# A change to a kernel

A Trainium2 kernel in raw Bass. Each change is traced through the code before it is run; then its result is given, and at the end why.

## The inputs

From the reference program:

~~~python
kernel_name = 'mk_decoder_preln_d1_seqx_r2_e27f69'
~~~

The reference program's inputs, by name, type and shape:

~~~text
x: float32 [2, 2048, 512]
ctx_768: float32 [2, 77, 384]
L0_attn_Wq: float32 [512, 512]
L0_attn_Wk: float32 [512, 512]
L0_attn_Wv: float32 [512, 512]
L0_attn_Wo_w: float32 [512, 512]
L0_attn_Wo_b: float32 [512]
L0_attn_span_w: float32 [512, 16]
L0_attn_span_b: float32 [16]
L0_xattn_Wq: float32 [512, 1024]
L0_xattn_Wk: float32 [384, 1024]
L0_xattn_Wv: float32 [384, 1024]
L0_xattn_Wout: float32 [1024, 512]
L0_xattn_bout: float32 [512]
L0_ffn_slot_query: float32 [1, 16, 512]
L0_ffn_d_Wq: float32 [512, 512]
L0_ffn_d_Wk: float32 [512, 512]
L0_ffn_d_Wv: float32 [512, 512]
L0_ffn_d_Wo: float32 [512, 512]
L0_ffn_d_bq: float32 [512]
L0_ffn_d_bk: float32 [512]
L0_ffn_d_bv: float32 [512]
L0_ffn_d_bo: float32 [512]
L0_ffn_c_Wq: float32 [512, 512]
L0_ffn_c_Wk: float32 [512, 512]
L0_ffn_c_Wv: float32 [512, 512]
L0_ffn_c_Wo: float32 [512, 512]
L0_ffn_c_bq: float32 [512]
L0_ffn_c_bk: float32 [512]
L0_ffn_c_bv: float32 [512]
L0_ffn_c_bo: float32 [512]
L0_ffn_e_ln_g: float32 [16, 512]
L0_ffn_e_ln_b: float32 [16, 512]
L0_ffn_e_W1: float32 [16, 512, 2048]
L0_ffn_e_b1: float32 [16, 2048]
L0_ffn_e_Wg: float32 [16, 512, 2048]
L0_ffn_e_bg: float32 [16, 2048]
L0_ffn_e_W2: float32 [16, 2048, 512]
L0_ffn_e_b2: float32 [16, 512]
~~~

## The kernel

This version passes the check below. Parts that the changes do not touch are left out, as marked.

~~~python
from contextlib import ExitStack
import concourse.bass as bass
from concourse import mybir
F32 = mybir.dt.float32
F32R = mybir.dt.float32r
BF16 = mybir.dt.bfloat16
I32 = mybir.dt.int32
ALU = mybir.AluOpType
ACT = mybir.ActivationFunctionType
AX = mybir.AxisListType
P = 128
B, T, D = 2, 2048, 512
KD = D // P
BLK = 512
NT = BLK // P
NBLK = B * T // BLK
BPB = T // BLK
EPS = 1e-5
HG, HPG, DH = 4, 4, 32
H = HG * HPG
# ... lines 21 to 24 left out
def identity(pool, tile, zeroed, ready):
    pool.memset(tile[:, :], 0.0).then_inc(zeroed, 1)
    pool.wait_ge(zeroed, 1)
    pool.affine_select(out=tile[:, :], in_=tile[:, :], compare_op=ALU.not_equal, fill=1.0,
                       base=0, pattern=[[-1, P]], channel_multiplier=1).then_inc(ready, 1)
# ... lines 30 to 45 left out
assert sum(len(at) for at in UNITS_AFTER.values()) == EARLY
# ... lines 47 to 51 left out
def project_self_attention(nc, sem, x, Wq, Wk, Wv, span_w, span_b, q_hi, q_lo, k_hi, k_lo, v_sc, z_sc,
# ... lines 53 to 56 left out
    with ExitStack() as ctx:
        sb = lambda name, shape, dt: ctx.enter_context(nc.sbuf_tensor(name, shape, dt))
        ps = lambda name, shape, dt: ctx.enter_context(nc.psum_tensor(name, shape, dt))
# ... lines 60 to 83 left out
        zeroed = sem("A_zeroed")
        ident_ready = sem("A_ident_ready")
# ... lines 86 to 109 left out
        made = sem("A_made")
# ... lines 111 to 121 left out
        def _(sp):
# ... lines 123 to 130 left out
            def transfers(i, final):
                for u in range(2):
# ... lines 133 to 149 left out
                    for n, (dst_hi, dst_lo) in enumerate(((q_hi, q_lo), (k_hi, k_lo))):
                        sp.wait_ge(lo_ready, (blk + 1) * LOS + (n + 1) * KD)
                        carry(sp, sp_carried)
                        at = slice(n * KD, (n + 1) * KD)
# ... lines 154 to 393 left out
def self_attention(nc, sem, q_hi, q_lo, k_hi, k_lo, v_sc, z_sc, a_sc, ident, identb, later_k, later_q, kh, qh, mx, mm_early):
    ITS = B * HG
    ROWS = HPG * NT
    with ExitStack() as ctx:
        sb = lambda name, shape, dt: ctx.enter_context(nc.sbuf_tensor(name, shape, dt))
        ps = lambda name, shape, dt: ctx.enter_context(nc.psum_tensor(name, shape, dt))
        ones = sb("B_ones", [P, DH], F32)
# ... lines 401 to 420 left out
        made = sem("B_made")
# ... lines 422 to 441 left out
        mixed = sem("B_mixed")
# ... lines 443 to 558 left out
        def _(dve):
# ... lines 560 to 599 left out
            def invert(it, qb, half):
                dve.wait_ge(den_out, it * BPB + qb + 2)
                at = slice(half * BLK // 2, (half + 1) * BLK // 2)
# ... lines 603 to 701 left out
        def _(pe):
# ... lines 703 to 741 left out
            def mix(it, f):
                w0 = width(f)
                qb, kb = FLAT[f]
                first, final = kb == 0, kb == NT * (qb + 1) - 1
                if kb == NT * qb:
                    pe.wait_ge(v_loaded[qb], 16 * (it + 1))
                if first:
                    pe.wait_ge(den_out, it * BPB + qb + 1)
                pe.wait_ge(exp_ready, it * HPG * STEPS + HPG * (f + 1) + SBANKS)
                for h in range(HPG):
                    cols = slice(h * DH, (h + 1) * DH)
                    nc.tensor.matmul(pD[cols, w0:], tiny[:, :], e[:, f % SLOTS_E, h, w0:],
                                     start=first, stop=False, tile_position=(0, h * DH))
                pe.wait_ge(masked, it * STEPS + f + 1)
                pe.wait_ge(masked_last, it * STEPS + f + 1)
                for h in range(HPG):
                    cols = slice(h * DH, (h + 1) * DH)
                    nc.tensor.matmul(pD[cols, w0:], ones[:, :], em[:, f % SLOTS_EM, h, w0:],
                                     start=False, stop=final, tile_position=(0, h * DH))
                if first:
                    pe.wait_ge(num_out, it * BPB + qb + 1)
                for h in range(HPG):
                    cols = slice(h * DH, (h + 1) * DH)
                    last = nc.tensor.matmul(pN[cols, w0:], v[:, kb, cols], em[:, f % SLOTS_EM, h, w0:],
                                            start=first, stop=final, tile_position=(0, h * DH))
                last.then_inc(mixed, 1)
# ... lines 768 to 791 left out
XH, XDH = 8, 128
CL, CD = 77, 384
KC = CD // P
KEYS = B * CL
# ... lines 796 to 802 left out
NS = 16
HS = H * NS
MS = HS // P
TILES = B * T // P
# ... lines 807 to 817 left out
def fold_weights(nc, sem, spare, ctx768, Wq, Wk, Wv, Wout, bout, slot_query, d_Wq, d_Wk, d_bq, d_bk,
                 wkx_hi, wkx_lo, vwo_hi, vwo_lo, dqk, dqb, early, wo_parts, x, a_sc, Wo, Wo_b, bias_loaded, tile_loaded, aT_loaded):
    with ExitStack() as ctx:
        sb = lambda name, shape, dt: ctx.enter_context(nc.sbuf_tensor(name, shape, dt))
# ... lines 822 to 826 left out
        ident = sb("W_ident", [P, P], F32)
# ... lines 828 to 830 left out
        sq, bo = early[0:NS, 6 * D:7 * D], early[0:1, 7 * D:8 * D]
# ... lines 832 to 841 left out
        vT = sb("W_vT", [P, XH, KEYS], F32)
# ... lines 843 to 847 left out
        bank = [ctx.enter_context(nc.psum_tensor(f"W_bank{n}", [P, BLK], F32)) for n in range(8)]
        zeroed = sem("W_zeroed")
        ident_ready = sem("W_ident_ready")
# ... lines 851 to 857 left out
        made = sem("W_made")
# ... lines 859 to 873 left out
        nth = {name: n for n, name in enumerate(names)}
        split = [name for name in names if name[0] in ("wkx", "vw")]
# ... lines 876 to 881 left out
        def split_halves(name):
            o = bank[nth[name] % 8]
            if name[0] == "wkx":
                _, k, g = name
                h0, h1 = GROUPS[g]
                at = slice(h0 * KEYS, h1 * KEYS)
# ... lines 888 to 971 left out
        def _(pe):
            def into(name):
                n = nth[name]
                if n >= 8:
                    wait_taken(pe, names[n - 8])
                return bank[n % 8]
# ... lines 978 to 1012 left out
            for t in range(XT):
# ... lines 1014 to 1016 left out
                else:
                    for j in range(HPG):
                        h = (t - XH) * HPG + j
                        last = nc.tensor.matmul(o[j * DH:(j + 1) * DH, :], vtail[:, h, :], wo[:, h, :], start=True, stop=(h > 0),
                                                tile_position=(0, j * DH))
# ... lines 1022 to 1058 left out
LAG_B, LAG_C, LAG_D = 1, 2, 3
def ticks(eng, body):
# ... lines 1061 to 1065 left out
            body(i, j, lambda t: True)
    for n in range(TILES, TILES + LAG_D):
# ... lines 1068 to 1079 stand in the diff
        room = spare.rearrange("p m t -> p (m t)")
        take = lambda n, size: room[:, n * D:n * D + size]
        wob, xin, aT = rooms_in(spare)
# ... lines 1083 to 1088 left out
        heads = small[:, 20:20 + 3 * XH].rearrange("p (n h) -> p n h", h=XH)
        nmx, total = heads[:, 0, :], heads[:, 1:3, :]
# ... lines 1091 to 1097 left out
        pA = ps("C_pA", [P, BLK], F32)
# ... lines 1099 to 1104 left out
        zeroed = sem("C_zeroed")
        ident_ready = sem("C_ident_ready")
# ... lines 1107 to 1127 left out
        xT_lo_ready = sem("C_xT_lo_ready")
        out_ready = sem("C_out_ready")
# ... lines 1130 to 1135 stand in the diff
        TP = [range(k, min(k + NT, XT)) for k in range(0, XT, NT)]
        NP = len(TP)
# ... lines 1138 to 1140 left out
        def _(sp):
            def load_at(i, j):
                load_token_tile(sp, xin, aT, x, a_sc, tile_loaded, aT_loaded, i % NBLK, j)
            def tick(i, j, valid):
# ... lines 1145 to 1152 left out
                if valid(c):
                    sp.wait_ge(xn_ready[1], c + 1)
                    sp.dma_start(x2_sc[c], x2[:, j % 2, :]).then_inc(stored[j % 2], 16)
                    sp.dma_start(xn_sc[c], xn3[:, j % 2, :]).then_inc(stored[j % 2], 16)
                if valid(d):
                    s = (j + 1) % 2
                    sp.wait_ge(xT_ready[1], d + 1)
                    sp.dma_start(xT_sc[d], xn3T[:, s, :, :]).then_inc(storedT[s], 16)
# ... lines 1161 to 1164 left out
            for j in range(NT):
                sp.wait_ge(tile_loaded[j], 16 * (NBLK + (j < 2)))
            for j in range(2):
                sp.wait_ge(aT_loaded[j], 16 * (TILES // 2 + 1))
# ... lines 1169 to 1174 stand in the diff
            pool.memset(tails[:, 0, 0:1], 1.0).then_inc(zeroed, 1)
            pool.wait_ge(zeroed, 4)
            pool.wait_ge(bias_loaded, 16)
# ... lines 1178 to 1180 left out
            def tick(i, j, valid):
                n = NT * i + j
                a, b, c = n, n - LAG_B, n - LAG_C
                if valid(a):
                    pool.wait_ge(tile_loaded[j], 16 * (i + 1))
# ... lines 1186 to 1200 left out
        def _(dve):
# ... lines 1202 to 1213 left out
            def probT_low(c, j, g):
# ... lines 1215 to 1217 left out
                at = slice(TP[g][0], TP[g][-1] + 1)
                nc.vector.tensor_tensor(probT_lo[:, j % 2, at, :], turned_prob(j, g),
                                        probT_hi[:, j % 2, at, :].bitcast(F32), ALU.subtract).then_inc(probT_lo_ready, 1)
            def split_outputs(t, j):
                dve.wait_ge(aT_rounded, t + 1)
                nc.vector.tensor_tensor(aT_lo[:, :, :], aT[:, j % 2, :, :], aT_hi[:, :, :].bitcast(F32),
# ... lines 1224 to 1230 stand in the diff
                    dve.wait_ge(score_ready, b + 1)
                    for g, (h0, h1) in enumerate(GROUPS):
                        last = nc.vector.tensor_reduce(nmx[:, h0:h1], pS[:, g, 0:(h1 - h0) * KEYS].rearrange("p (h c) -> p h c", c=KEYS),
                                                       AX.X, ALU.max)
# ... lines 1235 to 1240 left out
                if valid(a):
                    dve.wait_ge(projected, a + 1)
                    dve.wait_ge(xb_ready, a + 1)
                    nc.vector.tensor_tensor(xin[:, j, :], pA[:, :], xin[:, j, :], ALU.add).then_inc(x1_ready, 1)
                    dve.wait_ge(x1_ready, a + 1)
                    layer_norm(0, a, xin[:, j, :], xn2[:, :], lambda: at_least(dve, turned[0], a))
                if valid(b):
                    s = (j + 1) % 2
                    dve.wait_ge(exp_ready, b + 1)
                    at_least(dve, prob_ready, b)
# ... lines 1251 to 1256 stand in the diff
                    nc.vector.tensor_tensor(xn2T_lo[:, j % 2, :, :], pX[:, :].rearrange("p (k q) -> p k q", k=KD),
                                            xn2T_hi[:, j % 2, :, :].bitcast(F32), ALU.subtract).then_inc(xT_lo_ready, 1)
                if valid(a + 1) and valid(a):
                    split_outputs(a + 1, j + 1)
                if valid(c):
# ... lines 1262 to 1265 left out
                    nc.vector.tensor_tensor(x2[:, s, :], pO[:, :], xin[:, (j + NT - LAG_C) % NT, :], ALU.add).then_inc(x2_ready, 1)
# ... lines 1267 to 1270 left out
        def _(act):
            def probT_out(c, j, g):
# ... lines 1273 to 1275 left out
                at = slice(TP[g][0], TP[g][-1] + 1)
# ... lines 1277 to 1319 left out
        def _(pe):
# ... lines 1321 to 1342 left out
            def tick(i, j, valid):
# ... lines 1344 to 1358 left out
                if valid(a):
# ... lines 1360 to 1365 stand in the diff
                                                    stop=(g == HG - 1 and part == 2))
                    last.then_inc(projected, 1)
                if valid(d):
                    pe.wait_ge(xn_ready[1], d + 1)
                    pe.wait_ge(xT_lo_ready, upto(d + LAG_D))
# ... lines 1371 to 1375 left out
                if valid(d):
                    pe.wait_ge(xT_ready[1], d + 1)
                    pe.wait_ge(x1_ready, upto(d + LAG_D + 1))
# ... lines 1379 to 1390 left out
F = 2048
CF = F // BLK
R = B * NS
PIECES = 2 * KD + CF
DT = B * T // NS
DTT = DT // P
def load_expert(eng, ring, loaded, e, W1, Wg, W2, pieces):
    for n in pieces:
# ... lines 1399 to 1402 left out
        else:
            c = n - 2 * KD
            src = W2[e, c * BLK:(c + 1) * BLK, :].rearrange("(p j) n -> p (j n)", p=P)
            dst = ring[:, n, :]
        eng.dma_start(dst, src).then_inc(loaded[n], 16)
# ... lines 1408 to 1423 stand in the diff
        diag = sb("D_diag", [P, B, HS], F32)
        total = sb("D_total", [P, B, HS], F32)
        sinv = sb("D_sinv", [P, B, MS], F32)
        un = sb("D_un", [P, B, MS, D], F32)
        uT = sb("D_uT", [P, KD, H, B, NS], F32)
# ... lines 1429 to 1434 left out
        oaT = sb("D_oaT", [P, KD, R], F32)
# ... lines 1436 to 1440 left out
        brow = sb("D_brow", [NS * CF, 2, BLK], F32)
# ... lines 1442 to 1454 stand in the diff
        exp_ready = sem("D_exp_ready")
        total_ready = sem("D_total_ready")
        inv_ready = sem("D_inv_ready")
        made = sem("D_made")
        taken = sem("D_taken")
        mixed = sem("D_mixed")
        un_ready = sem("D_un_ready")
        step = sem("D_step")
        var_ready = sem("D_var_ready")
# ... lines 1464 to 1470 stand in the diff
            def tokens(n):
                sp.dma_start(xn[:, n % 2, :, :], xn_sc[n * CH:(n + 1) * CH].rearrange("t p d -> p t d")).then_inc(xn_loaded[n % 2], 16)
            tokens(0)
            tokens(1)
            for n, src in enumerate((b1, bg)):
                sp.dma_start(brow[:, n, :], src.rearrange("e (c f) -> (e c) f", c=CF)).then_inc(bias_loaded, 16)
# ... lines 1477 to 1482 left out
            sp.dma_start(wv[:, :, :], Wv.rearrange("(k p) n -> p k n", p=P)).then_inc(weights_loaded, 16)
            sp.dma_start(wo[:, :, :], Wo.rearrange("(k p) n -> p k n", p=P)).then_inc(weights_loaded, 16)
            ahead = PIECES - (CHUNKS - 2)
            load_expert(sp, ring, piece_loaded, 0, W1, Wg, W2, range(ahead))
            for n in range(2, CHUNKS):
                sp.wait_ge(mixed, n - 1)
                tokens(n)
                load_expert(sp, ring, piece_loaded, 0, W1, Wg, W2, [ahead + n - 2])
            sp.wait_ge(mixed, CHUNKS)
            sp.wait_ge(total_ready, B)
            load_second(sp, second, second_loaded, W1, range(KD - 1))
            sp.wait_ge(made, nth["out"] + 1)
# ... lines 1495 to 1504 stand in the diff
            nc.gpsimd.tensor_tensor(rstd[:, :], vare[:, :], power[0:R, :], ALU.pow).then_inc(rstd_ready, 1)
        @block.scalar
        def _(act):
            for n in range(CHUNKS):
# ... lines 1509 to 1513 left out
        def _(dve):
# ... lines 1515 to 1524 stand in the diff
                                        AX.X, ALU.max).then_inc(taken, 1)
                dve.wait_ge(taken, nth[("maxT", b)] + 1)
                nc.vector.tensor_tensor(top[:, b, :], smax[:, b, :], dqb[:, :], ALU.add).then_inc(max_step, 1)
                dve.wait_ge(max_step, 2 * b + 1)
                nc.vector.tensor_tensor(shift[:, b, :], dqb[:, :], top[:, b, :], ALU.subtract).then_inc(max_step, 1)
# ... lines 1530 to 1533 left out
            def shift_scores(b):
                row = bank[nth[("row", b)] % 4][:, 0:HS]
                dve.wait_ge(made, nth[("row", b)] + 1)
                for ch in range(NCH):
                    t = s[:, b, ch * CH:(ch + 1) * CH, :]
                    last = nc.vector.tensor_tensor(t, t, row.unsqueeze(1).broadcast_to([P, CH, HS]), ALU.add)
# ... lines 1540 to 1550 stand in the diff
                dve.wait_ge(made, nth[("bT", n)] + 1)
                nc.vector.tensor_copy(bT[:, n, :, :, :].rearrange("p e j c -> p j e c"),
                                      bank[nth[("bT", n)] % 4][:, 0:NT * NS * CF].rearrange("p (j e c) -> p j e c", j=NT, e=NS)
                                      ).then_inc(taken, 1)
# ... lines 1555 to 1569 stand in the diff
            dve.wait_ge(rows_loaded, 16 * 8)
# ... lines 1571 to 1577 stand in the diff
            nc.vector.bn_stats(stats[:, :], o[:, :]).then_inc(step, 1)
# ... lines 1579 to 1590 left out
        def _(pe):
            def into(name):
                n = nth[name]
                if n >= 4:
                    pe.wait_ge(taken, n - 3)
                return bank[n % 4]
            def mix(n):
                b, ch = divmod(n, NCH)
                pe.wait_ge(xn_loaded[n % 2], 16 * (n // 2 + 1))
                pe.wait_ge(exp_ready, n + 1)
                for t in range(CH):
                    for m in range(MS):
                        last = nc.tensor.matmul(pU[b * MS + m][:, :], s[:, b, ch * CH + t, m * P:(m + 1) * P], xn[:, n % 2, t, :],
# ... lines 1604 to 1610 stand in the diff
                last.then_inc(made, 1)
# ... lines 1612 to 1618 stand in the diff
            rows_of_shifts(1)
            pe.wait_ge(bias_loaded, 32)
            for n in range(2):
                out = into(("bT", n))
                rows = NS * CF
                for j in range(NT):
# ... lines 1625 to 1646 stand in the diff
            for h in range(H):
                for k in range(KD):
                    last = nc.tensor.matmul(out[0:R, h * DH:(h + 1) * DH], uT[:, k, h, :, :].rearrange("p b s -> p (b s)"),
                                            wv[:, k, h * DH:(h + 1) * DH], start=(k == 0), stop=(k == KD - 1))
            last.then_inc(made, 1)
            pe.wait_ge(taken, nth["heads"] + 1)
# ... lines 1653 to 1656 left out
            pe.wait_ge(taken, nth["oaT"] + 1)
# ... lines 1658 to 1667 left out
def combine_room(ring):
    weights = [ring[:, n, :].rearrange("p (k n) -> p k n", k=KD) for n in range(3)]
    tiles = ring[:, 3, :].rearrange("p (s n) -> p s n", n=D)
# ... lines 1671 to 1682 stand in the diff
        base = sb("E_base", [R, D], F32)
# ... lines 1684 to 1692 left out
        vT = sb("E_vT", [P, CF * NT, B, NS], F32)
# ... lines 1694 to 1696 left out
        pY = ps("E_pY", [P, BLK], F32)
        pQ = ps("E_pQ", [P, 2, 2, DT], F32)
# ... lines 1699 to 1705 stand in the diff
        q_made = sem("E_q_made")
# ... lines 1707 to 1713 left out
        v_clear = sem("E_v_clear")
# ... lines 1715 to 1721 left out
        def _(sp):
# ... lines 1723 to 1739 left out
            weights, tiles, bo, bias = combine_room(ring)
            sp.wait_ge(inner_made, 2 * NS - 1)
            for dst, src in zip(weights, (c_Wk, c_Wv, c_Wo)):
                sp.dma_start(dst, src.rearrange("(k p) n -> p k n", p=P)).then_inc(operands_loaded, 16)
            sp.wait_ge(inner_made, 2 * NS)
            for n, b in enumerate((c_bk, c_bv)):
                sp.dma_start(bias[:, n, :], b.rearrange("(g p) -> p g", p=P), allow_slow_non_contiguous=True).then_inc(operands_loaded, 16)
            sp.dma_start(bo, c_bo.partition_broadcast(P)).then_inc(operands_loaded, 16)
            for j in range(NT):
# ... lines 1749 to 1755 stand in the diff
            nc.gpsimd.tensor_tensor(base[:, :], o[:, :], rows[:, :], ALU.add).then_inc(zeroed, 1)
            with pool.Fori(1, NS) as e:
                pool.wait_ge(y_done, e)
                carry(pool, pool_carried)
# ... lines 1760 to 1766 stand in the diff
                for n in range(2):
                    last = nc.vector.tensor_tensor(
                        ug[:, n, :, :], pT[:, n, :].rearrange("p (q b s) -> p q b s", b=B, s=NS)[:, :, :, bass.ds(e, 1)].rearrange("p q b s -> p q (b s)"),
                        bT[:, n, :, :, :].rearrange("p e j c -> p (e j c)")[:, bass.ds(e * CF * NT, CF * NT)].unsqueeze(2).broadcast_to([P, CF * NT, B]),
# ... lines 1771 to 1775 left out
                nc.vector.reciprocal(sg[:, :, :, :], ex1[:, :, :, :]).then_inc(step, 1)
# ... lines 1777 to 1779 left out
                dve.wait_ge(v_clear, e + 1)
                nc.vector.tensor_tensor(vT[:, :, :, bass.ds(e, 1)].rearrange("p q b s -> p q (b s)"), si[:, 0, :, :], si[:, 1, :, :],
                                        ALU.mult).then_inc(v_ready, 1)
# ... lines 1783 to 1789 stand in the diff
            act.dma_start(cbq[:, :], c_bq.rearrange("(k p) -> p k", p=P), allow_slow_non_contiguous=True).then_inc(small_loaded, 16)
            act.dma_start(wq[:, :, :], c_Wq.rearrange("(k p) n -> p k n", p=P)).then_inc(small_loaded, 16)
            for u in range(2):
                act.dma_start(xq[:, u, :, :, :], xT_sc[u * DTT:(u + 1) * DTT].rearrange("t p k q -> p t k q")).then_inc(xq_loaded[u], 16)
# ... lines 1794 to 1800 left out
            with act.Fori(0, NS // 2) as i:
                for u in range(2):
# ... lines 1803 to 1811 left out
                    act.dma_start(xq[:, u, :, :, :], xT_sc[bass.ds((2 * i + 2 + u) % NS * DTT, DTT)].rearrange("t p k q -> p t k q")
                                  ).then_inc(xq_loaded[u], 16)
            for u in range(2):
# ... lines 1815 to 1826 stand in the diff
                    m = 2 * g + mm
# ... lines 1828 to 1831 left out
            def inner_products(e, n):
                at_least(pe, inner_taken, 2 * e)
                apart = n == 0 and isinstance(e, int) and e == 1
                if apart:
                    pe.wait_ge(second_loaded, 16 * KD)
                for k in range(KD):
                    piece = second[:, k, :] if apart else ring[:, n * KD + k, :]
                    if not apart:
                        pe.wait_ge(piece_loaded[n * KD + k], 16 * (e + (n == 1 or (isinstance(e, int) and e == 0))))
                    for c in range(CF):
                        last = nc.tensor.matmul(pI[c * R:(c + 1) * R, n, :], hT[:, k, :], piece[:, c * BLK:(c + 1) * BLK],
                                                start=(k == 0), stop=(k == KD - 1), tile_position=(0, c * R))
                last.then_inc(inner_made, 1)
            def pair(i):
                for u in range(2):
# ... lines 1847 to 1852 stand in the diff
                    at_least(pe, ug_ready, e)
# ... lines 1854 to 1861 left out
                    for c in range(CF):
                        pe.wait_ge(piece_loaded[2 * KD + c], 16 * (e + 1))
                    for j in range(NT):
                        for c in range(CF):
                            last = nc.tensor.matmul(pY[c * R:(c + 1) * R, :], vT[:, j * CF + c, :, :].rearrange("p b s -> p (b s)"),
                                                    ring[:, 2 * KD + c, j * D:(j + 1) * D], start=False, stop=False,
                                                    tile_position=(0, c * R), skip_group_check=True)
# ... lines 1869 to 1872 left out
            for c in range(CF):
                last = nc.tensor.matmul(pY[c * R:(c + 1) * R, :], zero[:, 0:R], zero[:, :], start=False, stop=True,
                                        tile_position=(0, c * R), skip_group_check=True)
            last.then_inc(y_done, 1)
            pe.wait_ge(y_copied, 1)
            pe.wait_ge(fold_ready, 1)
# ... lines 1879 to 1890 stand in the diff
        fold = sb("F_fold", [P, 2, R], F32)
# ... lines 1892 to 1898 left out
        total = sb("F_total", [P, H], F32)
# ... lines 1900 to 1906 left out
        pS = ps("F_pS", [P, 2, BLK], F32)
# ... lines 1908 to 1914 stand in the diff
        kv_made = sem("F_kv_made")
# ... lines 1916 to 1937 left out
        def _(sp):
            def load_at(t, j):
                sp.dma_start(x2[:, j, :], x2_sc[t]).then_inc(tile_loaded[j], 16)
# ... lines 1941 to 1951 left out
            for j in range(NT):
# ... lines 1953 to 1959 stand in the diff
            dve.wait_ge(o2_turned, 1)
# ... lines 1961 to 1967 stand in the diff
                for h in range(HPG):
                    rows = slice(h * DH, (h + 1) * DH)
# ... lines 1970 to 2010 left out
        def _(act):
# ... lines 2012 to 2033 left out
                                         ).then_inc(probT_ready, 1)
# ... lines 2035 to 2041 stand in the diff
            pe.wait_ge(o2T_ready, 1)
            pe.wait_ge(operands_loaded, TAKEN)
# ... lines 2044 to 2093 left out
def decoder_layer(nc, names, args):
    a = dict(zip(names, args))
    out = args[-1]
    def phase(program, *operands):
        taken = []
        def sem(name):
            taken.append(nc.alloc_semaphore(name))
            return taken[-1]
        program(nc, sem, *operands)
        nc.clear_and_free_semaphores(taken)
        nc.all_engine_barrier()
    dram = lambda name, *shape: nc.dram_tensor(name, shape, F32, kind="Internal").ap()
    heads = (NBLK, HG, P, BLK)
# ... lines 2107 to 2109 left out
    a_sc = dram("a_sc", *heads)
    x2_sc = dram("x2_sc", TILES, P, D)
    xn_sc = dram("xn_sc", TILES, P, D)
    xT_sc = dram("xT_sc", TILES, P, KD, P)
    attn = lambda name: a["L0_attn_" + name]
    xattn = lambda name: a["L0_xattn_" + name]
    ffn = lambda name: a["L0_ffn_" + name]
    with ExitStack() as both:
        sb = lambda name, shape, dt: both.enter_context(nc.sbuf_tensor(name, shape, dt))
        ident = sb("ident", [P, P], F32)
# ... lines 2120 to 2122 left out
        with nc.sbuf_tensor("weights", [P, 2, KD, D], F32) as weights:
            pass
        kh, qh = [sb(name, [P, BPB, BLK], F32R) for name in ("kh", "qh")]
        phase(project_self_attention, a["x"], attn("Wq"), attn("Wk"), attn("Wv"), attn("span_w"), attn("span_b"),
                               q_hi, q_lo, k_hi, k_lo, v_sc, z_sc, weights, ident, *triangles, kh, qh, mx, mm_early)
        phase(self_attention, q_hi, q_lo, k_hi, k_lo, v_sc, z_sc, a_sc, ident, *triangles, kh, qh, mx, mm_early)
    with ExitStack() as ffn_memory:
# ... lines 2130 to 2135 stand in the diff
            dqk, small = slots[:, 0:KD * HS].rearrange("p (k n) -> p k n", k=KD), slots[:, KD * HS:]
            split = [folded.enter_context(nc.sbuf_tensor(name, shape, F32R))
                     for name, shape in (("wkx_hi", [P, KD, XK]), ("wkx_lo", [P, KD, XK]), ("vwo_hi", [P, XT, D]), ("vwo_lo", [P, XT, D]))]
            with nc.sbuf_tensor("early", [P, 2 * HG * D], F32) as early:
                pass
            wo_parts = folded.enter_context(nc.sbuf_tensor("wo_parts", [P, 2 * HG * D], F32R))
            bias_loaded = nc.alloc_semaphore("bias_loaded")
            token_tile_loaded = [nc.alloc_semaphore(f"token_tile_loaded{s}") for s in range(NT)]
            aT_loaded = [nc.alloc_semaphore(f"aT_loaded{s}") for s in range(2)]
# ... lines 2145 to 2151 stand in the diff
            sb = lambda name, shape: expert_memory.enter_context(nc.sbuf_tensor(name, shape, F32))
            ring = sb("ring", [P, PIECES, F])
            o = sb("o", [R, D])
            hT = sb("hT", [P, KD, R])
            bT = sb("bT", [P, 2, NS, NT, CF])
            piece_loaded = [nc.alloc_semaphore(f"piece_loaded{n}") for n in range(PIECES)]
# ... lines 2158 to 2170 stand in the diff
        "L0_attn_Wk",
        "L0_attn_Wv",
# ... lines 2173 to 2206 left out
def kernel(**inputs):
# ... lines 2208 to 2213 left out
    for name in _INS:
        a = _np.ascontiguousarray(inputs[name])
        arrays[f"in_{name}_dram"] = a
        args.append(nc.dram_tensor(f"in_{name}_dram", a.shape, _mybir.dt.from_np(a.dtype), kind="ExternalInput").ap())
    args.append(nc.dram_tensor("out_0_dram", (2, 2048, 512), _mybir.dt.float32, kind="ExternalOutput").ap())
# ... lines 2219 to 2221 left out
~~~

## The check

Each version is built for the chip and then run in the instruction-level simulator with its race detector on. The run must end, and the outputs must be finite and agree with the reference within bounds. A version can fail by a data race, a semaphore race, a deadlock, NaN or inf, wrong values, a read of memory that it has not written, or a refusal by the build. The simulator fills memory that was never written with NaN and refuses most reads of bytes that still belong to an earlier tile.

## Change 1, to the kernel above

~~~diff
--- before.py
+++ after.py
@@ -1068,12 +1068,11 @@
         body(n // NT, n % NT, there)
 def upto(value, most=TILES):
     return min(value, most) if isinstance(value, int) else value
-def cross_attention(nc, sem, x, a_sc, wo_parts, bias_loaded, tile_loaded, aT_loaded, wkx_hi, wkx_lo, vwo_hi, vwo_lo, dqk, small, spare, x2_sc, xn_sc, xT_sc, s_sc):
+def cross_attention(nc, sem, x, a_sc, wo_parts, bias_loaded, tile_loaded, aT_loaded, wkx_hi, wkx_lo, vwo_hi, vwo_lo, dqk, small, spare, ident, rmax, x2_sc, xn_sc, xT_sc, s_sc):
     with ExitStack() as ctx:
         sb = lambda name, shape, dt: ctx.enter_context(nc.sbuf_tensor(name, shape, dt))
         ps = lambda name, shape, dt: ctx.enter_context(nc.psum_tensor(name, shape, dt))
         scores_of = s_sc.rearrange("p m t -> p (m t)")
-        ident = sb("C_ident", [P, P], F32)
         wo_hi, wo_lo = (wo_parts[:, r * HG * D:(r + 1) * HG * D].rearrange("p (g n) -> p g n", n=D) for r in range(2))
         aT_hi = sb("C_aT_hi", [P, HG, P], F32R)
         aT_lo = sb("C_aT_lo", [P, HG, P], F32R)
@@ -1130,6 +1129,7 @@
         x2_ready = sem("C_x2_ready")
         slot_ready = sem("C_slot_ready")
         slot_taken = sem("C_slot_taken")
+        rmax_ready = sem("C_rmax_ready")
         stored = [sem(f"C_stored{s}") for s in range(2)]
         storedT = [sem(f"C_storedT{s}") for s in range(2)]
         block = ctx.enter_context(nc.Block())
@@ -1169,6 +1169,7 @@
         @block.gpsimd
         def _(pool):
             identity(pool, ident, zeroed, ident_ready)
+            pool.memset(rmax[:, :, :], -3.0e38).then_inc(rmax_ready, 1)
             pool.memset(power[:, :], -0.5).then_inc(zeroed, 1)
             pool.memset(tails[:, :, 0:TAIL], 0.0).then_inc(zeroed, 1)
             pool.wait_ge(zeroed, 3)
@@ -1224,7 +1225,7 @@
                                         ALU.subtract).then_inc(aT_split, 1)
             def tick(i, j, valid):
                 n = NT * i + j
-                a, b, c = n, n - LAG_B, n - LAG_C
+                a, b, c, d = n, n - LAG_B, n - LAG_C, n - LAG_D
                 if isinstance(n, int) and n == 0:
                     split_outputs(0, 0)
                 if valid(b):
@@ -1251,6 +1252,11 @@
                     nc.vector.reciprocal(total[:, s, :], total[:, s, :]).then_inc(inv_ready, 1)
                 if valid(c):
                     probT_low(c, j, 2)
+                if valid(d):
+                    at = rmax[:, d // TB, :] if isinstance(d, int) else rmax[:, bass.ds(d // TB, 1), :].rearrange("p b n -> p (b n)")
+                    dve.wait_ge(slot_ready, d + 1)
+                    dve.wait_ge(rmax_ready, d + 1)
+                    nc.vector.tensor_tensor(at, pA[:, 0:HS], at, ALU.max).then_inc(rmax_ready, 1)
                 if valid(a):
                     dve.wait_ge(xT_ready[0], a + 1)
                     at_least(dve, score_ready, a - 1)
@@ -1360,6 +1366,7 @@
                     pe.wait_ge(aT_split, a + 1)
                     at_least(pe, x1_ready, a)
                     at_least(pe, slot_taken, upto(a - LAG_D, TILES))
+                    pe.wait_ge(rmax_ready, (a - LAG_D if not isinstance(a, int) else max(a - LAG_D, 0)) + 1)
                     for g in range(HG):
                         for part, (ap, wp) in enumerate(((aT_hi, wo_hi), (aT_lo, wo_hi), (aT_hi, wo_lo))):
                             last = nc.tensor.matmul(pA[:, :], ap[:, g, :], wp[:, g, :], start=(g == 0 and part == 0),
@@ -1408,16 +1415,14 @@
 def load_second(eng, second, loaded, W1, pieces):
     for k in pieces:
         eng.dma_start(second[:, k, :], W1[1, k * P:(k + 1) * P, :]).then_inc(loaded, 16)
-def dispatch(nc, sem, s_sc, dqb, spare, xn_sc, slot_query, Wv, bv, Wo, bo, ln_g, ln_b, b1, bg, W1, Wg, W2, ring, piece_loaded, second, second_loaded, o, hT, bT):
+def dispatch(nc, sem, s_sc, dqb, ident, rmax, spare, xn_sc, slot_query, Wv, bv, Wo, bo, ln_g, ln_b, b1, bg, W1, Wg, W2, ring, piece_loaded, second, second_loaded, o, hT, bT):
     with ExitStack() as ctx:
         sb = lambda name, shape, dt: ctx.enter_context(nc.sbuf_tensor(name, shape, dt))
         CH = 4
         NCH = TB // CH
         CHUNKS = B * NCH
-        ident = sb("D_ident", [P, P], F32)
         power = sb("D_power", [P, 1], F32)
         ones = sb("D_ones", [P, P], F32)
-        rmax = sb("D_rmax", [P, B, HS], F32)
         smax = sb("D_smax", [P, B, MS], F32)
         top = sb("D_top", [P, B, MS], F32)
         shift = sb("D_shift", [P, B, MS], F32)
@@ -1442,13 +1447,11 @@
         bank = [ctx.enter_context(nc.psum_tensor(f"D_bank{n}", [P, BLK], F32)) for n in range(4)]
         pU = [ctx.enter_context(nc.psum_tensor(f"D_pU{n}", [P, BLK], F32)) for n in range(4)]
         zeroed = sem("D_zeroed")
-        ident_ready = sem("D_ident_ready")
         ones_ready = sem("D_ones_ready")
         xn_loaded = [sem(f"D_xn_loaded{s}") for s in range(2)]
         rows_loaded = sem("D_rows_loaded")
         weights_loaded = sem("D_weights_loaded")
         bias_loaded = sem("D_bias_loaded")
-        tile_max = sem("D_tile_max")
         max_step = sem("D_max_step")
         diag_ready = sem("D_diag_ready")
         shifted = sem("D_shifted")
@@ -1464,7 +1467,7 @@
         rstd_ready = sem("D_rstd_ready")
         block = ctx.enter_context(nc.Block())
         names = ([(kind, b) for b in range(B) for kind in ("maxT", "row")] + [("bT", n) for n in range(2)]
-                 + ["den"] + [("uT", b, m) for b in range(B) for m in range(MS)] + ["heads", "oaT", "out", "hT"])
+                 + [name for b in range(B) for name in (("den", b), ("uT", b, 0), ("uT", b, 1))] + ["heads", "oaT", "out", "hT"])
         nth = {name: n for n, name in enumerate(names)}
         @block.sync
         def _(sp):
@@ -1495,10 +1498,9 @@
             load_second(sp, second, second_loaded, W1, [KD - 1])
         @block.gpsimd
         def _(pool):
-            identity(pool, ident, zeroed, ident_ready)
             pool.memset(ones[:, :], 1.0).then_inc(ones_ready, 1)
             pool.memset(power[:, :], -0.5).then_inc(zeroed, 1)
-            pool.wait_ge(zeroed, 2)
+            pool.wait_ge(zeroed, 1)
             pool.wait_ge(rows_loaded, 16 * 8)
             nc.gpsimd.tensor_tensor(rows[:, 0, :], rows[:, 0, :], rows[:, 1, :], ALU.add).then_inc(zeroed, 1)
             pool.wait_ge(var_ready, 1)
@@ -1515,10 +1517,6 @@
             def take(name, dst, src):
                 dve.wait_ge(made, nth[name] + 1)
                 nc.vector.tensor_copy(dst, src).then_inc(taken, 1)
-            def token_max(b):
-                for m in range(MS):
-                    at = slice(m * P, (m + 1) * P)
-                    nc.vector.tensor_reduce(rmax[:, b, at], s[:, b, :, at].rearrange("p t n -> p n t"), AX.X, ALU.max).then_inc(tile_max, 1)
             def shifts(b):
                 dve.wait_ge(made, nth[("maxT", b)] + 1)
                 nc.vector.tensor_reduce(smax[:, b, :], bank[nth[("maxT", b)] % 4][:, 0:HS].rearrange("p (m t) -> p m t", m=MS),
@@ -1540,11 +1538,8 @@
                     last.then_inc(shifted, 1)
                 dve.wait_ge(shifted, (b + 1) * NCH)
                 dve.sem_inc(taken, 1)
-            dve.wait_ge(ident_ready, 1)
-            token_max(0)
             shifts(0)
             shift_scores(0)
-            token_max(1)
             shifts(1)
             shift_scores(1)
             for n in range(2):
@@ -1555,15 +1550,14 @@
             for b in range(B):
                 dve.wait_ge(exp_ready, (b + 1) * NCH)
                 nc.vector.tensor_reduce(total[:, b, :], s[:, b, :, :].rearrange("p t n -> p n t"), AX.X, ALU.add).then_inc(total_ready, 1)
-            dve.wait_ge(made, nth["den"] + 1)
-            nc.vector.reciprocal(sinv[:, :, :], bank[nth["den"] % 4][:, 0:B * MS].rearrange("p (b m) -> p b m", b=B)).then_inc(taken, 1)
-            dve.wait_ge(taken, nth["den"] + 1)
-            dve.wait_ge(mixed, CHUNKS)
             for b in range(B):
+                dve.wait_ge(made, nth[("den", b)] + 1)
+                nc.vector.reciprocal(sinv[:, b, :], bank[nth[("den", b)] % 4][:, 0:MS]).then_inc(taken, 1)
+                dve.wait_ge(taken, nth[("den", b)] + 1)
+                dve.wait_ge(mixed, (b + 1) * NCH)
                 for m in range(MS):
                     nc.vector.tensor_scalar(un[:, b, m, :], pU[b * MS + m][:, :], sinv[:, b, m:m + 1], None, ALU.mult
                                             ).then_inc(un_ready, 1)
-            for b in range(B):
                 for m in range(MS):
                     take(("uT", b, m), uT[:, :, m * H // MS:(m + 1) * H // MS, b, :],
                          bank[nth[("uT", b, m)] % 4][:, :].rearrange("p (k h s) -> p k h s", k=KD, s=NS))
@@ -1571,7 +1565,7 @@
             dve.wait_ge(made, nth["heads"] + 1)
             nc.vector.tensor_tensor(oa[:, :], bank[nth["heads"] % 4][0:R, :], rows[:, 2, :], ALU.add).then_inc(taken, 1)
             take("oaT", oaT[:, :, :], bank[nth["oaT"] % 4][:, 0:KD * R].rearrange("p (k r) -> p k r", k=KD))
-            dve.wait_ge(zeroed, 3)
+            dve.wait_ge(zeroed, 2)
             dve.wait_ge(made, nth["out"] + 1)
             nc.vector.tensor_tensor(o[:, :], bank[nth["out"] % 4][0:R, :], rows[:, 0, :], ALU.add).then_inc(taken, 1)
             dve.wait_ge(taken, nth["out"] + 1)
@@ -1604,7 +1598,6 @@
                                                 start=(ch == 0 and t == 0), stop=(ch == NCH - 1 and t == CH - 1))
                 last.then_inc(mixed, 1)
             def rows_of_shifts(b):
-                pe.wait_ge(tile_max, (b + 1) * MS)
                 out = into(("maxT", b))
                 for m in range(MS):
                     last = nc.tensor.transpose(out[:, m * P:(m + 1) * P], rmax[:, b, m * P:(m + 1) * P], ident[:, :])
@@ -1612,7 +1605,19 @@
                 pe.wait_ge(diag_ready, b + 1)
                 out = into(("row", b))
                 nc.tensor.matmul(out[:, 0:HS], ones[:, :], diag[:, b, :], start=True, stop=True).then_inc(made, 1)
-            pe.wait_ge(ident_ready, 1)
+            def denominators(b):
+                pe.wait_ge(total_ready, b + 1)
+                out = into(("den", b))
+                for m in range(MS):
+                    last = nc.tensor.matmul(out[:, m:m + 1], total[:, b, m * P:(m + 1) * P], ones[:, 0:1], start=True, stop=True)
+                last.then_inc(made, 1)
+            def turn_mixed(b):
+                for m in range(MS):
+                    pe.wait_ge(un_ready, b * MS + m + 1)
+                    out = into(("uT", b, m))
+                    for k in range(KD):
+                        last = nc.tensor.transpose(out[:, k * P:(k + 1) * P], un[:, b, m, k * P:(k + 1) * P], ident[:, :])
+                    last.then_inc(made, 1)
             pe.wait_ge(ones_ready, 1)
             rows_of_shifts(0)
             mix(0)
@@ -1625,22 +1630,14 @@
                     last = nc.tensor.transpose(out[:, j * rows:(j + 1) * rows], brow[:, n, :].rearrange("r (p j) -> r j p", j=NT)[:, j, :],
                                                ident[0:rows, 0:rows])
                 last.then_inc(made, 1)
-            for n in range(1, CHUNKS):
+            for n in range(1, CHUNKS - 2):
                 mix(n)
-            pe.wait_ge(total_ready, B)
-            out = into("den")
-            for b in range(B):
-                for m in range(MS):
-                    last = nc.tensor.matmul(out[:, b * MS + m:b * MS + m + 1], total[:, b, m * P:(m + 1) * P], ones[:, 0:1],
-                                            start=True, stop=True)
-            last.then_inc(made, 1)
-            for b in range(B):
-                for m in range(MS):
-                    pe.wait_ge(un_ready, b * MS + m + 1)
-                    out = into(("uT", b, m))
-                    for k in range(KD):
-                        last = nc.tensor.transpose(out[:, k * P:(k + 1) * P], un[:, b, m, k * P:(k + 1) * P], ident[:, :])
-                    last.then_inc(made, 1)
+            denominators(0)
+            mix(CHUNKS - 2)
+            turn_mixed(0)
+            mix(CHUNKS - 1)
+            denominators(1)
+            turn_mixed(1)
             pe.wait_ge(taken, nth[("uT", B - 1, MS - 1)] + 1)
             pe.wait_ge(weights_loaded, 32)
             out = into("heads")
@@ -1671,12 +1668,11 @@
     bo = ring[:, 4, 0:D]
     bias = ring[:, 4, D:D + 2 * HG].rearrange("p (n g) -> p n g", n=2)
     return weights, tiles, bo, bias
-def experts(nc, sem, W1, Wg, W2, b2, xT_sc, c_Wq, c_bq, ring, piece_loaded, second, second_loaded, o, hT, bT, qc, o2, c_Wk, c_bk, c_Wv, c_bv, c_Wo, c_bo,
+def experts(nc, sem, ident, W1, Wg, W2, b2, xT_sc, c_Wq, c_bq, ring, piece_loaded, second, second_loaded, o, hT, bT, qc, o2, c_Wk, c_bk, c_Wv, c_bv, c_Wo, c_bo,
             x2_sc, operands_loaded, tile_loaded):
     with ExitStack() as ctx:
         sb = lambda name, shape, dt: ctx.enter_context(nc.sbuf_tensor(name, shape, dt))
         ps = lambda name, shape, dt: ctx.enter_context(nc.psum_tensor(name, shape, dt))
-        ident = sb("E_ident", [P, P], F32)
         fold = sb("E_fold", [P, R], F32)
         zero = sb("E_zero", [P, BLK], F32)
         rows = sb("E_rows", [R, D], F32)
@@ -1699,7 +1695,6 @@
         pool_carried = sem("E_pool_carried")
         sp_carried = sem("E_sp_carried")
         zeroed = sem("E_zeroed")
-        ident_ready = sem("E_ident_ready")
         fold_ready = sem("E_fold_ready")
         small_loaded = sem("E_small_loaded")
         xq_loaded = [sem(f"E_xq_loaded{s}") for s in range(2)]
@@ -1749,7 +1744,6 @@
                 sp.dma_start(tiles[:, j, :], x2_sc[j]).then_inc(tile_loaded[j], 16)
         @block.gpsimd
         def _(pool):
-            identity(pool, ident, zeroed, ident_ready)
             pool.memset(zero[:, :], 0.0).then_inc(zeroed, 1)
             pool.memset(vT[:, :, :, :], 0.0).then_inc(v_clear, 1)
             pool.wait_ge(small_loaded, 16 * 4)
@@ -1760,7 +1754,6 @@
                 pool.memset(vT[:, :, :, :], 0.0).then_inc(v_clear, 1)
         @block.vector
         def _(dve):
-            dve.wait_ge(ident_ready, 1)
             nc.vector.tensor_reduce(fold[:, :], ident[:, :].rearrange("p (c r) -> p r c", r=R), AX.X, ALU.add).then_inc(fold_ready, 1)
             with dve.Fori(0, NS) as e:
                 dve.wait_ge(turned, e + 1)
@@ -1783,7 +1776,7 @@
             dve.wait_ge(y_done, NS + 1)
             nc.vector.tensor_copy(ysb[:, :], pY[:, :]).then_inc(y_copied, 1)
             dve.wait_ge(y_sum, 1)
-            dve.wait_ge(zeroed, 3)
+            dve.wait_ge(zeroed, 2)
             nc.vector.tensor_tensor(o2[:, :], pI[0:R, 0, :], base[:, :], ALU.add).then_inc(o2_ready, 1)
         @block.scalar
         def _(act):
@@ -1815,12 +1808,12 @@
                 act.wait_ge(xq_loaded[u], 16 * (NS // 2 + 1))
         @block.tensor
         def _(pe):
-            pe.wait_ge(ident_ready, 1)
-            pe.wait_ge(zeroed, 2)
-            pe.wait_ge(v_clear, 1)
-            for c in range(CF):
-                nc.tensor.matmul(pY[c * R:(c + 1) * R, :], vT[:, 0, :, :].rearrange("p b s -> p (b s)"), zero[:, :], start=True, stop=False,
-                                 tile_position=(0, c * R), skip_group_check=True)
+            def clear_sums():
+                pe.wait_ge(zeroed, 1)
+                pe.wait_ge(v_clear, 1)
+                for c in range(CF):
+                    nc.tensor.matmul(pY[c * R:(c + 1) * R, :], vT[:, 0, :, :].rearrange("p b s -> p (b s)"), zero[:, :], start=True, stop=False,
+                                     tile_position=(0, c * R), skip_group_check=True)
             def queries(u, e, g):
                 at_least(pe, q_taken, 2 * e)
                 for mm in range(2):
@@ -1847,6 +1840,8 @@
                     e = 2 * i + u
                     for n in range(2):
                         inner_products(e, n)
+                    if isinstance(e, int) and e == 0:
+                        clear_sums()
                     pe.wait_ge(small_loaded, 64)
                     pe.wait_ge(xq_loaded[u], 16 * (i + 1))
                     queries(u, e, 0)
@@ -1879,12 +1874,11 @@
             nc.tensor.matmul(pI[0:R, 0, :], fold[:, :], ysb[:, :], start=True, stop=True).then_inc(y_sum, 1)
 CSCALE = 1.0 / DH ** 0.5
 TB = T // P
-def combine(nc, sem, o2, qc, ring, operands_loaded, tile_loaded, x2_sc, out):
+def combine(nc, sem, ident, o2, qc, ring, operands_loaded, tile_loaded, x2_sc, out):
     RT = R // B
     with ExitStack() as ctx:
         sb = lambda name, shape, dt: ctx.enter_context(nc.sbuf_tensor(name, shape, dt))
         ps = lambda name, shape, dt: ctx.enter_context(nc.psum_tensor(name, shape, dt))
-        ident = sb("F_ident", [P, P], F32)
         (wk, wv, wo), x2, bo, bias = combine_room(ring)
         o2T = sb("F_o2T", [P, KD, R], F32)
         kv = sb("F_kv", [P, D], F32)
@@ -1908,7 +1902,6 @@
         pO = ps("F_pO", [P, 2, BLK], F32)
         sp_carried = sem("F_sp_carried")
         zeroed = sem("F_zeroed")
-        ident_ready = sem("F_ident_ready")
         o2_turned = sem("F_o2_turned")
         o2T_ready = sem("F_o2T_ready")
         fold_ready = sem("F_fold_ready")
@@ -1953,7 +1946,6 @@
                 sp.wait_ge(tile_loaded[j], 16 * (TILES // NT + 1))
         @block.gpsimd
         def _(pool):
-            identity(pool, ident, zeroed, ident_ready)
             pool.memset(bd[:, :, :, :, :, :], 0.0).then_inc(zeroed, 1)
         @block.vector
         def _(dve):
@@ -1961,7 +1953,7 @@
             nc.vector.tensor_copy(o2T[:, :, :], pV[:, 0:KD * R].rearrange("p (k r) -> p k r", k=KD)).then_inc(o2T_ready, 1)
             nc.vector.tensor_reduce(fold[:, :, :], ident[:, :].rearrange("p (n c r) -> p n r c", n=2, r=R), AX.X, ALU.add
                                     ).then_inc(fold_ready, 1)
-            dve.wait_ge(zeroed, 2)
+            dve.wait_ge(zeroed, 1)
             dve.wait_ge(operands_loaded, TAKEN)
             dve.wait_ge(kv_turned, 1)
             for n in (1, 0):
@@ -2035,7 +2027,6 @@
             ticks(act, tick)
         @block.tensor
         def _(pe):
-            pe.wait_ge(ident_ready, 1)
             for k in range(KD):
                 last = nc.tensor.transpose(pV[:, k * R:(k + 1) * R], o2[:, k * P:(k + 1) * P], ident[0:R, 0:R])
             last.then_inc(o2_turned, 1)
@@ -2130,6 +2121,8 @@
         qc = ffn_memory.enter_context(nc.sbuf_tensor("qc", [P, KD, B * T], F32))
         slot_scores, spare = qc[:, 0:MS, :], qc[:, MS:, :]
         dqb = ffn_memory.enter_context(nc.sbuf_tensor("dqb", [P, MS], F32))
+        ident2 = ffn_memory.enter_context(nc.sbuf_tensor("ident2", [P, P], F32))
+        rmax = ffn_memory.enter_context(nc.sbuf_tensor("rmax", [P, B, HS], F32))
         with ExitStack() as folded:
             sb = lambda name, shape: folded.enter_context(nc.sbuf_tensor(name, shape, F32))
             slots = sb("slots", [P, KD * HS + SMALL])
@@ -2145,7 +2138,7 @@
             phase(fold_weights, qc, a["ctx_768"], xattn("Wq"), xattn("Wk"), xattn("Wv"), xattn("Wout"), xattn("bout"), ffn("slot_query"),
                          ffn("d_Wq"), ffn("d_Wk"), ffn("d_bq"), ffn("d_bk"), *split, dqk, dqb,
                          early, wo_parts, a["x"], a_sc, attn("Wo_w"), attn("Wo_b"), bias_loaded, token_tile_loaded, aT_loaded)
-            phase(cross_attention, a["x"], a_sc, wo_parts, bias_loaded, token_tile_loaded, aT_loaded, *split, dqk, small, spare,
+            phase(cross_attention, a["x"], a_sc, wo_parts, bias_loaded, token_tile_loaded, aT_loaded, *split, dqk, small, spare, ident2, rmax,
                             x2_sc, xn_sc, xT_sc, slot_scores)
         o2 = ffn_memory.enter_context(nc.sbuf_tensor("o2", [R, D], F32))
         with ExitStack() as expert_memory:
@@ -2158,13 +2151,13 @@
             second, second_loaded = qc[:, :, B * T // 2:], nc.alloc_semaphore("second_loaded")
             operands_loaded = nc.alloc_semaphore("operands_loaded")
             tile_loaded = [nc.alloc_semaphore(f"tile_loaded{s}") for s in range(NT)]
-            phase(dispatch, slot_scores, dqb, spare, xn_sc, ffn("slot_query"), ffn("d_Wv"), ffn("d_bv"), ffn("d_Wo"), ffn("d_bo"),
+            phase(dispatch, slot_scores, dqb, ident2, rmax, spare, xn_sc, ffn("slot_query"), ffn("d_Wv"), ffn("d_bv"), ffn("d_Wo"), ffn("d_bo"),
                      ffn("e_ln_g"), ffn("e_ln_b"), ffn("e_b1"), ffn("e_bg"), ffn("e_W1"), ffn("e_Wg"), ffn("e_W2"),
                      ring, piece_loaded, second, second_loaded, o, hT, bT)
-            phase(experts, ffn("e_W1"), ffn("e_Wg"), ffn("e_W2"), ffn("e_b2"), xT_sc, ffn("c_Wq"), ffn("c_bq"),
+            phase(experts, ident2, ffn("e_W1"), ffn("e_Wg"), ffn("e_W2"), ffn("e_b2"), xT_sc, ffn("c_Wq"), ffn("c_bq"),
                     ring, piece_loaded, second, second_loaded, o, hT, bT, qc, o2, ffn("c_Wk"), ffn("c_bk"), ffn("c_Wv"), ffn("c_bv"), ffn("c_Wo"), ffn("c_bo"),
                     x2_sc, operands_loaded, tile_loaded)
-            phase(combine, o2, qc, ring, operands_loaded, tile_loaded, x2_sc, out)
+            phase(combine, ident2, o2, qc, ring, operands_loaded, tile_loaded, x2_sc, out)
 _INS = ["x",
         "ctx_768",
         "L0_attn_Wq",
~~~

### Trace

1. The diff, in order.
 - `cross_attention` takes `ident` and `rmax` as operands, drops `C_ident`, adds semaphore `rmax_ready`. Pool memsets `rmax` to -3.0e38. DVE takes `max(pA[:, 0:HS], rmax)` at lag D. PE waits on `rmax_ready` before projecting into `pA`.
 - `dispatch` drops its ident, `rmax`, `tile_max` and `token_max`. "den" is split into ("den", 0) and ("den", 1), and the DVE and PE tails are interleaved. The `zeroed` counts drop by one.
 - `experts` drops its ident, moves the `pY` clearing after the first inner products, and lowers its `zeroed` counts.
 - `combine` drops its ident and lowers its `zeroed` count.
 - `decoder_layer` allocates `ident2` (512 B) and `rmax` (2*256*4 = 2048 B per partition) for the FFN life.

2. First writes. `ident2` is written by `identity(pool, ident, ...)` in cross attention. `rmax` is written by the memset on the same queue. The later phases read both after `nc.all_engine_barrier()`. Every removed ident wait therefore has a barrier in its place, and the allocation lives in `ffn_memory`, which outlasts all four phases. Inside cross attention `zeroed` still gets ident, power and tails, so `wait_ge(zeroed, 3)` holds, and the rmax memset uses its own semaphore.

3. `rmax_ready` counts. The memset gives 1. DVE for d=0 waits 1 and makes 2. For d=16 it waits 17 and makes 18. For d=31 it waits 32 and makes 33. Can a different increment meet the wait for 1? DVE's first increment sits behind that wait, so only the memset can. Each DVE read-modify-write waits on the previous one; the Trainium skill's VectorE page says that a DRAIN does not make a same-engine read-after-write safe.

4. Indexing. `d // TB` with TB = 16 is 0 for d = 0..15 and 1 for d = 16..31. The drain ticks n = 32..34 pass integers, so d = 29..31 selects 1. The symbolic view [P, 1, 256] rearranges to [P, 256], as does the integer view. There is one PSUM input, one SBUF input and an fp32 output to SBUF, all legal on VectorE.

5. Overwriting `pA` in steady state. At tick n PE projects tile a = n after `rmax_ready >= a-3+1`, which means the maxima of tiles 0..n-4 are done. The slot scores of tile n-4 were the last content, so they are consumed. For a = 0..3 the wait is 1. For a = 4 it is 2, met by the max of tile 0 in DVE tick 3.

6. Overwriting `pA` in the drain, where `valid(a)` is false and the new wait is skipped. Can slot scores for 29 land on an unread 28?
 - At n = 32 PE waits `xT_lo_ready` at `upto(32)` = 32. DVE issues that increment in tick 31, behind the max of 28.
 - At n = 33 PE waits `xn_ready[1] >= 31`. The norm for c = 30 comes from `x2` of DVE tick 32, issued after the max of 29.
 - At n = 34, `xn_ready[1] >= 32` likewise follows DVE tick 33 and the max of 30.
 VectorE is strict FIFO, so the chain closes all three.

7. Could the wait on `slot_ready` in DVE tick n block PE? The slot matmul for d = n-3 needs `xn_ready[1] >= d+1` (DVE tick n-1), `xT_lo_ready >= n` (tick n-1) and `x1_ready >= n+1`, issued earlier in DVE tick n. The PE lines before it at 1344 to 1358 and 1371 to 1375 are left out. The printed waits show no need for anything DVE does after the max.

8. Two readers of `pA`. The `slot_taken` copy into the score buffer is among left-out lines, presumably on ACT. If so, both it and DVE read the bank after `slot_ready` with no order between them. The Trainium skill's PSUM page counts concurrent ACT and DVE reads of one bank and quadrant as a collision on silicon. The bytes are not modified, so there is no read/write data race here; whether the check flags two reads remains open. This is the main risk.

9. Values. The former `token_max` took the max over tiles of s. The running max over `pA[:, 0:HS]` gives the same number if the left-out copy is plain. Block b covers 16 tiles, matching TB. The initial -3.0e38 is finite.

10. Dispatch bank order. nth: maxT0 0, row0 1, maxT1 2, row1 3, bT 4 and 5, den0 6, uT 7 and 8, den1 9, uT 10 and 11, heads 12, oaT 13, out 14, hT 15. `into` for den0 waits `taken >= 3`, for den1 `>= 6`, for uT(1,1) `>= 8`. DVE increments `taken` in that same order, and PE increments `made` in that same order.

11. Dispatch progress. CHUNKS is 8. PE does mixes 1..5, den0 (`total_ready >= 1`), mix 6, then `turn_mixed(0)`, which needs `un_ready` 1 and 2. DVE first finishes both totals, needing `exp_ready` 8. The exp's waits are left out of the print; presumably exp waits on shifts, not mixes. DVE then needs `made >= 7` and `mixed >= 4`, both already issued. For b = 1 it needs `mixed >= 8`, and mix 7 precedes den1. SP's tokens wait for `mixed` n-1 at most, so xn for chunks 6 and 7 arrives. There is no cycle. `zeroed`: power 1, rows sum 2; waits 1 and 2 match.

12. Experts. `zeroed`: zero 1, base 2; waits 1 and 2 match. `clear_sums` reads `vT[:, 0]` later than before. Can DVE write `vT` for e = 0 first? DVE waits `turned >= 1`, whose PE transposes are issued after `clear_sums`, and the skill states MATMULs complete in program order. The first accumulation into `pY` also follows it. The existing test `isinstance(e, int) and e == 1` points to a peeled pair, so e == 0 is reached as an integer. In `combine`, the bd memset gives 1 and the wait is 1.

13. Space. Cross attention, experts and combine grow by 2048 B, fold by 2560 B, dispatch by nothing. The totals cannot be formed from the printed lines.

14. Weighing. The counts, bank rotation and first writes all close. The riskiest new access is DVE's read of `pA`: against PE's overwrite it is closed by the `rmax_ready` wait and, in the drain, by `xn_ready[1]`. What stays open is the pair of readers and an unseen space total. The forecast is a pass.

Verdict before the run: it passes the check (chance of passing: 72 in 100).

### Result

The version failed with a data race.

~~~text
PsumBankConflict: PSUM bank conflict (core 0): DVE READ(C_pA) and the earlier Activation READ(C_pA) both use PSUM bank 0, partitions 0-31, and nothing orders them: the earlier instruction is Activation instruction #1590 and engine DVE is only synchronized with Activation instructions through #1589.
Prior Instruction I-9574 : ACT Activation wait:S[C_slot_ready]>=1 out=[dt.float32@qc_set:[[16384, 128], [1, 256]]] in=[dt.float32@C_pA_set:[[512, 128], [1, 256]], 0, 1, 0] func=ActivationFunctionType.Copy  update:S[C_slot_taken]++1
Current Instruction I-9092 : DVE TensorTensor wait:S[C_rmax_ready]>=1 out=[dt.float32@rmax_set:[[512, 128], [1, 256]]] in=[dt.float32@C_pA_set:[[512, 128], [1, 256]], dt.float32@rmax_set:[[512, 128], [1, 256]]] op=AluOpType.max  update:S[C_rmax_ready]++1
~~~

## Trying a fix

Step 8 found this fault: DVE's `max` (I-9092) and the Activation copy (I-9574, #1590, `C_slot_ready`>=1) both read `C_pA` in bank 0, and DVE is synchronized only through #1589. DVE has to wait for the copy's `slot_taken`, later in its tick, and PE for `rmax_ready` before its next slot scores.

~~~diff
--- before.py
+++ after.py
@@ -1253,9 +1253,4 @@
                 if valid(c):
                     probT_low(c, j, 2)
-                if valid(d):
-                    at = rmax[:, d // TB, :] if isinstance(d, int) else rmax[:, bass.ds(d // TB, 1), :].rearrange("p b n -> p (b n)")
-                    dve.wait_ge(slot_ready, d + 1)
-                    dve.wait_ge(rmax_ready, d + 1)
-                    nc.vector.tensor_tensor(at, pA[:, 0:HS], at, ALU.max).then_inc(rmax_ready, 1)
                 if valid(a):
                     dve.wait_ge(xT_ready[0], a + 1)
@@ -1265,4 +1260,9 @@
                 if valid(a + 1) and valid(a):
                     split_outputs(a + 1, j + 1)
+                if valid(d):
+                    at = rmax[:, d // TB, :] if isinstance(d, int) else rmax[:, bass.ds(d // TB, 1), :].rearrange("p b n -> p (b n)")
+                    dve.wait_ge(slot_taken, d + 1)
+                    dve.wait_ge(rmax_ready, d + 1)
+                    nc.vector.tensor_tensor(at, pA[:, 0:HS], at, ALU.max).then_inc(rmax_ready, 1)
                 if valid(c):
                     s = j % 2
@@ -1383,4 +1383,5 @@
                 if valid(d):
                     pe.wait_ge(xT_ready[1], d + 1)
+                    pe.wait_ge(rmax_ready, d + 1)
                     pe.wait_ge(x1_ready, upto(d + LAG_D + 1))
                     for k in range(KD):
~~~

`slot_taken >= d + 1` puts the copy of tile d before its maximum, and PE's waits on `rmax_ready` put that maximum before the next contents of `pA`, hence before the next copy, in the drain too. The new risk is a deadlock if the left-out Activation tick needs the second norm of the same DVE tick before its copy. That is unlikely. A hidden fault in dispatch or experts remains possible, so a pass is likely but not sure. Chance of passing: 82 in 100.

The patched version passed the check.

The run confirms the order copy, then maximum; the patched version was not run on a chip. The patch cures the fault. It gives up the overlap of the two reads. No run tested the move, the `slot_taken` wait or the PE wait alone. Step 6 closed n = 32 by `xT_lo_ready`, whose increment the move now puts before the maximum; but `xn_ready[1] >= 30` there follows the second norm of DVE tick 31, which comes after the maximum of tile 28. With step 6's argument for n = 33 and 34 the second norm orders all three drain ticks, so the PE wait is likely spare. That the Activation copy needs nothing later from that DVE tick was a guess at left-out lines.

## Why change 1 failed

The deciding rule is in the Trainium skill's PSUM page: two engines must not use one bank and quadrant at once, reads against reads included. Before the change the Activation copy read the slot scores in `pA`, the printed lines show no other reader of them, and `at_least(pe, slot_taken, upto(a - LAG_D, TILES))` kept the next projection, and so DVE's own read of `pA`, behind it.

A chip would be harmed if the reads overlap: that page measures ScalarE-read with VectorE-read raising `PSUM_COLLISION` on 20 of 20 executes, with mostly wrong data. An overlap of this pair on a chip is not run.

The trace in hindsight. Step 8 went wrong. It found the exact pair and cited the collision rule, then wrote "there is no read/write data race here; whether the check flags two reads remains open". The result counts this PSUM bank conflict between two reads as a data race, so a data race in this check needs no write. The printed code gave strong grounds for the fault: `at_least(pe, slot_taken, upto(a - LAG_D, TILES))` before PE reuses `pA` shows another consumer of that bank signalling `slot_taken`, while the added DVE lines wait only on `slot_ready` and `rmax_ready`. The engine of that consumer is in left-out lines; step 8 presumed ACT, and the message confirms it. Step 14 then passed over an open fault and forecast a pass: it named DVE's read of `pA` as the riskiest new access, but closed it only against PE's overwrite and left the pair of readers open. Step 3's "Each DVE read-modify-write waits on the previous one" is sound, and orders DVE only with itself and the memset. Step 9's equality of values holds only for reads that do not collide.

To carry over. When a change adds a second engine's read of a PSUM bank and quadrant that another engine already drains, check that some wait orders one reader after the other; a shared wait on the producer leaves them free to collide even though neither writes.
